# A change to a kernel

A Trainium2 kernel in raw Bass. Each change is traced through the code before it is run; then its result is given, and at the end why.

## The inputs

From the reference program:

~~~python
kernel_name = 'mk_conv_seq_d2_conv_nhwc512_r4_3c9ce2'
~~~

The reference program's inputs, by name, type and shape:

~~~text
x: float32 [4, 32, 32, 128]
L0_conv_attn_mask: float32 [16, 64, 64]
L0_conv_norm1_g: float32 [128]
L0_conv_norm1_b: float32 [128]
L0_conv_qkv_w: float32 [384, 128]
L0_conv_qkv_b: float32 [384]
L0_conv_proj_w: float32 [128, 128]
L0_conv_proj_b: float32 [128]
L0_conv_norm2_g: float32 [128]
L0_conv_norm2_b: float32 [128]
L0_conv_fc1_w: float32 [1024, 128]
L0_conv_fc1_b: float32 [1024]
L0_conv_fc2_w: float32 [128, 512]
L0_conv_fc2_b: float32 [128]
L1_conv_Wq: float32 [128, 16]
L1_conv_bq: float32 [16]
L1_conv_Wk: float32 [128, 16]
L1_conv_bk: float32 [16]
L1_conv_Wv: float32 [128, 128]
L1_conv_bv: float32 [128]
L1_conv_gamma: float32 [1]
~~~

## The kernel

This version passes the check below. Parts that the changes do not touch are left out, as marked.

~~~python
from contextlib import ExitStack
import concourse.bass as bass
import numpy as np
from concourse import mybir
F32 = mybir.dt.float32
F16 = mybir.dt.float16
BF16 = mybir.dt.bfloat16
ALU = mybir.AluOpType
ACT = mybir.ActivationFunctionType
AX = mybir.AxisListType
B, H, W, DIM = 4, 32, 32, 128
WIN, SHIFT = 8, 4
HEADS, HD = 16, 8
NWIN = (H // WIN) * (W // WIN)
WTOK = WIN * WIN
PAIRS = NWIN * B // 2
# ... lines 17 to 20 left out
HIDDEN = 4 * DIM
HBLK = HIDDEN // 128
CQK = DIM // 8
NB = H * W
BT = NB // 128
# ... lines 26 to 28 left out
ROWS = 32
HP = HEADS // 2
MAXROW = 3 * HD
def at(start, size):
    return bass.ds(start, size)
def build(nc, t):
    ctx = ExitStack()
    with ctx:
        def sb(name, shape, dt=F32):
            return ctx.enter_context(nc.sbuf_tensor(name, shape, dt))
        def sem(name):
            return ctx.enter_context(nc.semaphore(name))
        qkv_w = sb("qkv_w", [128, 3 * DIM])
        qkv_b = sb("qkv_b", [33, 3 * DIM])
        g1b1 = sb("g1b1", [128, 4])
        w_scaled = sb("w_scaled", [128, 2 * HIDDEN])
        qkv_w16 = sb("qkv_w16", [128, 2, 3 * DIM], F16)
        qkv_b16 = sb("qkv_b16", [33, 3 * DIM], F16)
        sel33 = sb("sel33", [33, 128], F16)
        rope = sb("rope", [128, 2, 2, HD])
        ident = sb("ident", [128, 128])
        ident16 = sb("ident16", [128, 128], F16)
        identb = sb("identb", [128, 128], BF16)
        proj_w = sb("proj_w", [64, 2, DIM])
        proj_b = sb("proj_b", [128, DIM])
        fc1_w = sb("fc1_w", [128, 2 * HIDDEN])
        fc1_w16 = sb("fc1_w16", [128, 2, 2 * HIDDEN], F16)
        fc1_b = sb("fc1_b", [128, 2 * HBLK])
        fc1_bias = sb("fc1_bias", [128, 2 * HBLK])
        fc2_w = sb("fc2_w", [128, HBLK, DIM])
        fc2_ws = sb("fc2_ws", [128, HBLK, DIM])
# ... lines 60 to 62 left out
        wv = sb("wv", [128, DIM])
        ln_const = sb("ln_const", [128, 3, TPC])
        ones = sb("ones", [128, 128])
        mask_f = sb("mask_f", [128, 2, NWIN, WTOK])
        mask16 = sb("mask16", [128, 3, 2, NWIN, WTOK], BF16)
        mask_max = sb("mask_max", [128, 2, NWIN])
        mask_any = sb("mask_any", [128, 2, NWIN])
        x_all = sb("x_all", [128, PAIRS, DIM])
        a_all = sb("a_all", [128, PAIRS, 2, HP, HD])
        until_mlp = ExitStack()
        xn_all = until_mlp.enter_context(nc.sbuf_tensor("xn_all", [128, CHUNKS, 2, TPC, 128], F16))
        v_hi = until_mlp.enter_context(nc.sbuf_tensor("v_hi", [128, PAIRS, HP, 2, 2, HD + 1], F16))
        v_lo = until_mlp.enter_context(nc.sbuf_tensor("v_lo", [128, PAIRS, HP, 2, 2, HD + 1], F16))
        ps = ctx.enter_context(nc.psum_tensor("ps", [128, 8, 512], F32))
        loaded = sem("loaded")
        x_loaded = [sem(f"x_loaded{c}") for c in range(CHUNKS)]
        prep_dve = sem("prep_dve")
        prep_pe = sem("prep_pe")
        prep_pool = sem("prep_pool")
        ln_stats = sem("ln_stats")
        ln_pool = sem("ln_pool")
        ln_rstd = sem("ln_rstd")
        ln_norm = sem("ln_norm")
        ln_hi = sem("ln_hi")
        ln_lo = sem("ln_lo")
        ln_turned = sem("ln_turned")
        ln_ready = sem("ln_ready")
        qkv_done = sem("qkv_done")
        rope_done = sem("rope_done")
        vhi_done = sem("vhi_done")
        vlo_done = sem("vlo_done")
        r_done = sem("r_done")
        hi_done = sem("hi_done")
# ... lines 96 to 101 stand in the diff
        mlo_done = sem("mlo_done")
        t2_done = sem("t2_done")
        q2_ready = sem("q2_ready")
        st_done = sem("st_done")
        exp_done = sem("exp_done")
        phi_done = sem("phi_done")
        plo_done = sem("plo_done")
        pv_done = sem("pv_done")
        rec_done = sem("rec_done")
        norm_done = sem("norm_done")
        def wait(eng, s, value):
            if not isinstance(value, int) or value > 0:
                eng.wait_ge(s, value)
        N_LOADS = 20
        with ExitStack() as st:
            def tmp(name, shape, dt=F32):
                return st.enter_context(nc.sbuf_tensor(name, shape, dt))
            stats = tmp("stats", [128, 2, TPC, 6])
            mv = tmp("mv", [128, 2, TPC, 2])
            veps = tmp("veps", [128, 2, TPC])
# ... lines 122 to 125 left out
            xh = tmp("xh", [128, 2, CHUNK], F16)
            xl = tmp("xl", [128, 2, CHUNK], F16)
            mrest = tmp("mrest", [128, 2, NWIN, WTOK])
            with nc.Block() as block:
                @block.sync
                def _(sp):
                    for c in range(CHUNKS):
                        sp.dma_start(x_all[:, TPC * c:TPC * c + TPC, :],
                                     t["x"][:, TPC * c:TPC * c + TPC, :]).then_inc(x_loaded[c], 16)
                        if c == 0:
                            for dst, name in ((qkv_w, "qkv_w"), (qkv_b, "qkv_b"), (g1b1, "g1b1"), (ident16, "ident16"),
                                              (ident, "ident"), (sel33, "sel33")):
                                sp.dma_start(dst[:], t[name]).then_inc(loaded, 16)
                    for dst, name in ((rope, "rope"), (mask_f, "mask"), (identb, "identb"), (proj_w, "proj_w"),
# ... lines 140 to 142 left out
                        sp.dma_start(dst[:], t[name]).then_inc(loaded, 16)
                @block.vector
                def _(dve):
                    def norm(c):
# ... lines 147 to 150 left out
                        for k in range(TPC):
                            last = dve.tensor_scalar(xn[:, c % 2, 128 * k:128 * k + 128], x_all[:, TPC * c + k, :],
                                                     rstd[:, c % 2, k:k + 1], nmr[:, c % 2, k:k + 1], ALU.mult, ALU.add)
                        last.then_inc(ln_norm, 1)
                    def ready(c):
                        dve.wait_ge(ln_turned, c + 1)
                        dve.tensor_copy(xn_all[:, c].rearrange("p s t q -> p (s t q)"),
                                        ps[:, c % 2, :].bitcast(F16)).then_inc(ln_ready, 1)
# ... lines 159 to 175 left out
                    dve.tensor_scalar(w_scaled[:, 0:3 * DIM], qkv_w[:], g1b1[:, 0:1], WSCALE, ALU.mult, ALU.mult)\
                        .then_inc(prep_dve, 1)
                    dve.wait_ge(prep_dve, 1)
                    dve.tensor_copy(qkv_w16[:, 0, :], w_scaled[:, 0:3 * DIM]).then_inc(prep_dve, 1)
# ... lines 180 to 202 left out
                    dve.tensor_tensor(fc1_bias[:], ps[:, 3, 0:2 * HBLK], fc1_b[:], ALU.add).then_inc(prep_dve, 1)
# ... lines 204 to 206 left out
                    dve.tensor_scalar(fc2_ws[:], fc2_w[:], 1.0 / WSCALE, None, ALU.mult).then_inc(prep_dve, 1)
                    m = mask_f[:]
                    dve.tensor_copy(mask16[:, 0], m).then_inc(prep_dve, 1)
                    dve.wait_ge(prep_dve, 13)
                    dve.tensor_tensor(mrest[:], m, mask16[:, 0], ALU.subtract).then_inc(prep_dve, 1)
                    dve.wait_ge(prep_dve, 14)
                    dve.tensor_copy(mask16[:, 1], mrest[:]).then_inc(prep_dve, 1)
                    dve.wait_ge(prep_dve, 15)
                    dve.tensor_tensor(mask16[:, 2], mrest[:], mask16[:, 1], ALU.subtract).then_inc(prep_dve, 1)
                    for part in range(2):
                        dve.tensor_reduce(mask_max[:, part, :], mask16[:, part, 0], AX.X, ALU.max,
                                          apply_absolute_value=True).then_inc(prep_dve, 1)
                @block.gpsimd
                def _(pool):
                    pool.wait_ge(loaded, 16 * N_LOADS)
                    for c in range(CHUNKS):
# ... lines 223 to 225 left out
                        pool.tensor_tensor(veps[:, c % 2, :], mv[:, c % 2, :, 1], ln_const[:, 1, :], ALU.add)\
                            .then_inc(ln_pool, 1)
                        pool.tensor_tensor(nmean[:, c % 2, :], mv[:, c % 2, :, 0], ln_const[:, 2, :], ALU.mult)\
# ... lines 229 to 233 left out
                        pool.tensor_tensor(nmr[:, c % 2, :], nmean[:, c % 2, :], rstd[:, c % 2, :], ALU.mult)\
# ... lines 235 to 238 left out
                        pool.tensor_tensor(xl[:, c % 2, :], xn[:, c % 2, :], xh[:, c % 2, :], ALU.subtract)\
                            .then_inc(ln_lo, 1)
                    pool.wait_ge(prep_dve, 18)
                    pool.partition_all_reduce(mask_any[:].rearrange("p a w -> p (a w)"),
                                              mask_max[:].rearrange("p a w -> p (a w)"), 128,
                                              bass.bass_isa.ReduceOp.max).then_inc(prep_pool, 1)
                    pool.memset(v_hi[:], 0.0).then_inc(prep_pool, 1)
                    pool.memset(v_lo[:], 0.0).then_inc(prep_pool, 1)
                    pool.wait_ge(prep_pool, 3)
                    for e in range(2):
                        pool.memset(v_hi[64 * e:64 * e + 64, :, :, e, :, HD:HD + 1], WSCALE).then_inc(prep_pool, 1)
                @block.scalar
                def _(act):
                    for c in range(CHUNKS):
# ... lines 253 to 256 left out
                        act.activation(xh[:, c % 2, :], xn[:, c % 2, :], ACT.Copy).then_inc(ln_hi, 1)
                @block.tensor
                def _(pe):
                    pe.wait_ge(loaded, 16 * N_LOADS)
                    for c in range(CHUNKS):
                        pe.wait_ge(ln_lo, c + 1)
                        if c >= 2:
                            pe.wait_ge(ln_ready, c - 1)
                        out = ps[:, c % 2, :].bitcast(F16).rearrange("p (s t q) -> p s t q", s=2, t=TPC)
                        for s, src in enumerate((xh, xl)):
                            for k in range(TPC):
                                last = pe.transpose(out[:, s, k, :], src[:, c % 2, 128 * k:128 * k + 128], ident16[:])
                        last.then_inc(ln_turned, 1)
                    pe.matmul(ps[0:33, 2, 0:3 * DIM], g1b1[:, 1:2].broadcast_to([128, 33]), qkv_w[:], start=True,
                              stop=True).then_inc(prep_pe, 1)
                    for k in range(2 * HBLK):
                        last = pe.matmul(ps[:, 3, k:k + 1], fc1_w[:, 128 * k:128 * k + 128], g1b1[:, 3:4],
                                         start=True, stop=True)
                    last.then_inc(prep_pe, 1)
        with ExitStack() as st:
            def tmp(name, shape, dt=F32):
                return st.enter_context(nc.sbuf_tensor(name, shape, dt))
            ta = tmp("ta", [128, 2, 2, HEADS, HD])
            tb = tmp("tb", [128, 2, 2, HEADS, HD])
            rot = tmp("rot", [128, 2, 2, HEADS, HD])
# ... lines 282 to 295 stand in the diff
                for n in range(FIRST, LOOP_FROM):
                    body(n, n // 2, n % 2)
                with eng.Fori(LOOP_FROM // 2, LOOP_TO // 2) as it:
                    for u in range(2):
                        body(it * 2 + u, it, u)
                for n in range(LOOP_TO, LAST + 1):
# ... lines 302 to 423 stand in the diff
                            lo = q_rows[:, u, :, MAXROW + 1]
                            dve.tensor_scalar(hi, mx[:, u, :], -1.0 / MSCALE, None, ALU.mult).then_inc(mhi_done, 1)
# ... lines 426 to 524 stand in the diff
        until_mlp.close()
        x2_all = sb("x2_all", [128, B, NWIN, WTOK])
        a_ready = sem("a_ready")
        a_turned = sem("a_turned")
        at_act = sem("at_act")
        at_dve = sem("at_dve")
        xb_ready = sem("xb_ready")
        prj_done = sem("prj_done")
        x1_ready = sem("x1_ready")
        l2_stats = sem("l2_stats")
        l2_pool = sem("l2_pool")
        l2_rstd = sem("l2_rstd")
        l2_norm = sem("l2_norm")
        l2_hi = sem("l2_hi")
        l2_lo = sem("l2_lo")
        l2_turned = sem("l2_turned")
        l2_ready = sem("l2_ready")
        gate_done = sem("gate_done")
        up_done = sem("up_done")
# ... lines 544 to 548 left out
        with ExitStack() as st:
            def tmp(name, shape, dt=F32):
                return st.enter_context(nc.sbuf_tensor(name, shape, dt))
            a_s = tmp("a_s", [128, 2, TPC, 2, 64])
            a_t = tmp("a_t", [64, 2, 2, 2 * TPC, 64])
            xb = tmp("xb", [128, 2, TPC, DIM])
            x1 = tmp("x1", [128, 2, TPC, DIM])
# ... lines 556 to 562 left out
            yh = tmp("yh", [128, 2, CHUNK], F16)
            yl = tmp("yl", [128, 2, CHUNK], F16)
            y_t = tmp("y_t", [128, 2, 2, CHUNK], F16)
# ... lines 566 to 568 left out
            def steps(eng, body):
                body(0, 0, True, False)
                body(1, 1, True, True)
                with eng.Fori(1, CHUNKS // 2) as it:
                    for u in range(2):
                        body(it * 2 + u, u, True, True)
                body(CHUNKS, 0, False, True)
            with nc.Block() as block:
                @block.gpsimd
                def _(pool):
                    pool.wait_ge(norm_done, PAIRS)
                    def body(c, u, front, back):
                        if not front:
                            return
                        wait(pool, a_turned, c - 1)
                        pool.tensor_copy(a_s[:, u].rearrange("p t e d -> p (t e d)"),
                                         a_all[:, at(c * TPC, TPC)].rearrange("p t e h d -> p (t e h d)"))\
                            .then_inc(a_ready, 1)
                        wait(pool, x1_ready, c - 1)
                        pool.tensor_tensor(xb[:, u], x_all[:, at(c * TPC, TPC)],
                                           proj_b[:].unsqueeze(1).broadcast_to([128, TPC, DIM]), ALU.add).then_inc(xb_ready, 1)
                        pool.wait_ge(l2_stats, c * 2 + 2)
                        wait(pool, l2_norm, c - 1)
                        pool.tensor_tensor(veps[:, u, :], mv[:, u, :, 1], ln_const[:, 1, :], ALU.add).then_inc(l2_pool, 1)
                        pool.tensor_tensor(nmean[:, u, :], mv[:, u, :, 0], ln_const[:, 2, :], ALU.mult).then_inc(l2_pool, 1)
# ... lines 594 to 596 left out
                        pool.tensor_tensor(nmr[:, u, :], nmean[:, u, :], rstd[:, u, :], ALU.mult).then_inc(l2_rstd, 1)
                        pool.wait_ge(l2_hi, c + 1)
                        wait(pool, l2_turned, c - 1)
                        pool.tensor_tensor(yl[:, u, :], yn[:, u, :], yh[:, u, :], ALU.subtract).then_inc(l2_lo, 1)
                    steps(pool, body)
                @block.tensor
                def _(pe):
                    pe.wait_ge(norm_done, PAIRS)
# ... lines 605 to 609 left out
                    def fc2(c, k):
                        pe.wait_ge(h_done, c * HBLK + k + 1)
                        pe.matmul(ps[:, 7, :], fc2_ws[:, k, :], hid[:, k % 2, :], start=(k == 0), stop=False,
                                  skip_group_check=True).then_inc(h_used, 1)
                    def body(c, u, front, back):
                        if front:
                            pe.wait_ge(a_ready, c + 1)
                            wait(pe, at_act, c)
                            wait(pe, at_dve, c)
                            for k in range(2 * TPC):
                                last = pe.matmul(ps[0:64, k // 4, 128 * (k % 4):128 * (k % 4) + 128],
                                                 a_s[:, u, k // 2, k % 2, :], ident[:], start=(k % 4 == 0), stop=True,
                                                 skip_group_check=True)
                            last.then_inc(a_turned, 1)
                        if back:
                            b = c - 1
                            v = 1 - u
                            for k in range(HBLK):
                                if k == 0:
                                    pe.wait_ge(l2_ready, b + 1)
                                wait(pe, silu_done, b * HBLK + (k - 1) if not isinstance(b, int) or b * HBLK + k > 1 else 0)
                                fc1(b, v, HBLK + k, 3 + 2 * (k % 2), gate_done)
                                wait(pe, h_done, b * HBLK + (k - 1) if not isinstance(b, int) or b * HBLK + k > 1 else 0)
                                fc1(b, v, k, 4 + 2 * (k % 2), up_done)
                                if k == 1:
                                    wait(pe, x2_done, b)
                                if k >= 1:
                                    fc2(b, k - 1)
                        if front:
                            pe.wait_ge(at_act, c + 1)
                            pe.wait_ge(at_dve, c + 1)
                            wait(pe, l2_ready, c)
                            for k in range(TPC):
                                for r in range(2):
                                    last = pe.matmul(ps[:, 2, 128 * k:128 * k + 128],
                                                     a_t[:, u, r, 2 * k:2 * k + 2, :],
                                                     proj_w[:, r, :], start=(k == 0 and r == 0), stop=(r == 1),
                                                     skip_group_check=True)
# ... lines 648 to 665 left out
                def _(dve):
                    def body(c, u, front, back):
                        if front:
                            dve.wait_ge(a_turned, c + 1)
                            wait(dve, prj_done, c - 1)
                            dve.tensor_copy(a_t[:, u, :, 0:TPC, :], ps[0:64, 0, :].rearrange("p (k r q) -> p r k q", r=2, q=64))\
                                .then_inc(at_dve, 1)
                        if back:
                            b = c - 1
                            for k in range(HBLK):
# ... lines 676 to 679 left out
                                dve.scalar_tensor_tensor(out=hid[:, k % 2, :], in0=ps[:, 4 + 2 * (k % 2), :],
                                                         scalar=fc1_bias[:, k:k + 1], in1=sg[:, k % 2, :], op0=ALU.add,
                                                         op1=ALU.mult).then_inc(h_done, 1)
                        if front:
                            dve.wait_ge(prj_done, c + 1)
                            dve.wait_ge(xb_ready, c + 1)
                            wait(dve, mlp_done, c - 1)
                            dve.tensor_tensor(x1[:, u].rearrange("p t q -> p (t q)"), ps[:, 2, :],
                                              xb[:, u].rearrange("p t q -> p (t q)"), ALU.add).then_inc(x1_ready, 1)
                            dve.wait_ge(x1_ready, c + 1)
                            wait(dve, l2_rstd, c - 1)
# ... lines 691 to 699 left out
                            wait(dve, l2_lo, c - 1)
# ... lines 701 to 709 left out
                def _(act):
                    def body(c, u, front, back):
                        if front:
                            act.wait_ge(a_turned, c + 1)
                            wait(act, prj_done, c - 1)
                            act.activation(a_t[:, u, :, TPC:2 * TPC, :],
                                           ps[0:64, 1, :].rearrange("p (k r q) -> p r k q", r=2, q=64), ACT.Copy).then_inc(at_act, 1)
# ... lines 717 to 725 left out
                        if front:
                            act.wait_ge(l2_norm, c + 1)
                            wait(act, l2_turned, c - 1)
                            act.activation(yh[:, u, :], yn[:, u, :], ACT.Copy).then_inc(l2_hi, 1)
# ... lines 730 to 759 left out
        with ExitStack() as st:
            def tmp(name, shape, dt=F32):
                return st.enter_context(nc.sbuf_tensor(name, shape, dt))
            xs = tmp("xs", [128, NB])
# ... lines 764 to 768 left out
            mx = tmp("mx4", [128, BT])
# ... lines 770 to 779 left out
            with nc.Block() as block:
                @block.gpsimd
                def _(pool):
# ... lines 783 to 790 left out
                    def body(b, it, u):
                        pool.wait_ge(o_ready, b + 1)
                        pool.tensor_copy(xs[:], x2_all[:, at(b, 1)].rearrange("p a w q -> p (a w q)")).then_inc(xs_ready, 1)
# ... lines 794 to 801 left out
                def _(pe):
                    pe.wait_ge(pads_set, 4)
                    def body(b, it, u):
# ... lines 805 to 810 left out
                        for n in range(BT):
                            last = pe.matmul(ps[:, 4 + n // 4, 128 * (n % 4):128 * (n % 4) + 128],
                                             xs[:, 128 * n:128 * n + 128], wv[:], start=(n % 4 == 0), stop=True,
                                             skip_group_check=True)
# ... lines 815 to 854 left out
                def _(dve):
                    def body(b, it, u):
                        for k, rows in ((0, f_rows), (1, g_rows)):
# ... lines 858 to 860 left out
                            dve.scalar_tensor_tensor(out=rows[0:64, :], in0=fgh[:, k, :], scalar=fg_b[:, 2 + k:3 + k],
                                                     in1=fg[:, k, :], op0=ALU.mult, op1=ALU.add).then_inc(fg_ready, 1)
# ... lines 863 to 870 left out
                        dve.tensor_scalar(mtmp[96:97, :], m96, -1.0 / MSCALE, None, ALU.mult).then_inc(mrow_tmp, 1)
                        dve.tensor_scalar(f_rows[64:65, :], m64, -1.0 / MSCALE, None, ALU.mult).then_inc(mrow_ready, 1)
                        dve.wait_ge(mrow_tmp, b + 1)
                        dve.scalar_tensor_tensor(out=f_rows[96:97, :], in0=m96, scalar=-1.0 / MSCALE,
                                                 in1=mtmp[96:97, :], op0=ALU.mult, op1=ALU.subtract)\
# ... lines 876 to 879 left out
                        dve.reciprocal(rden[:], ps[:, 0:2, :].rearrange("p a b -> p (a b)")).then_inc(rden_done, 1)
                        dve.wait_ge(rden_done, b + 1)
                        dve.wait_ge(pv4_done, b * BT + BT)
                        dve.tensor_tensor(o4[:], ps[:, 2:4, :].rearrange("p a b -> p (a b)"), rden[:], ALU.mult)\
                            .then_inc(scaled_done, 1)
                        dve.wait_ge(scaled_done, b * 2 + 1)
                        dve.tensor_scalar(rden[:], o4[:], cols[:, 2:3], cols[:, 1:2], ALU.add, ALU.mult)\
                            .then_inc(scaled_done, 1)
                        dve.wait_ge(scaled_done, b * 2 + 2)
                        dve.wait_ge(stored[u], it * 16 + 16)
                        dve.tensor_tensor(ob[:, u, :], rden[:], xs[:], ALU.add).then_inc(o_ready, 1)
                    batches(dve, body)
                @block.scalar
                def _(act):
                    def body(b, it, u):
# ... lines 895 to 899 left out
                        act.activation(val[:].rearrange("p n d -> p (n d)"), ps[:, 4:6, :].rearrange("p a b -> p (a b)"),
                                       ACT.Copy).then_inc(v_ready, 1)
                        for m in range(BT):
# ... lines 903 to 906 left out
                            act.activation(e4[:, m % 3, :], ps[:, 4 + 2 * (m % 2):6 + 2 * (m % 2), :]
                                           .rearrange("p a b -> p (a b)"), ACT.Exp).then_inc(exp4_done, 1)
                    batches(act, body)
                @block.sync
                def _(sp):
                    for u in range(2):
                        sp.sem_inc(stored[u], 16)
                    def body(b, it, u):
                        sp.wait_ge(o_ready, b + 2)
                        sp.dma_start(t["out"][at(b, 1)].rearrange("a p n -> (a p) n"), ob[:, u, :]).then_inc(stored[u], 16)
# ... lines 917 to 919 left out
def _rope_tables():
    d1 = HD // 4
    inv = (10000.0 ** (-(np.arange(d1, dtype=np.float32) / d1))).astype(np.float32)
    pos = np.arange(WIN, dtype=np.float32)
    ang = pos[:, None] * inv
    rows = np.broadcast_to(ang[:, None, :], (WIN, WIN, d1)).reshape(WTOK, d1)
    cols = np.broadcast_to(ang[None, :, :], (WIN, WIN, d1)).reshape(WTOK, d1)
    a = np.concatenate([rows, cols], 1).astype(np.float32)
    cos, sin = np.cos(a), np.sin(a)
    c = np.concatenate([cos, cos], 1)
    s = np.concatenate([sin, -sin], 1)
    table = np.stack([c, s]) / WSCALE
    both = np.stack([table * HD ** -0.5, table], 2)
    both = np.concatenate([both, both], 1)
    return np.ascontiguousarray(both.transpose(1, 0, 2, 3)).astype(np.float32)
def kernel(**inputs):
    import concourse.bacc as bacc
    from concourse.bass_utils import run_bass_kernel_spmd
    def a(name):
        return np.asarray(inputs[name])
    def L0(name):
        return a("L0_conv_" + name)
    def L1(name):
        return a("L1_conv_" + name)
# ... lines 944 to 952 stand in the diff
    fc1_b = L0("fc1_b").reshape(2 * HBLK, 128).T
    zero = np.zeros(DIM, np.float32)
    lo_f = np.repeat(np.array([0, 0, -1, -1], np.float32), CQK)
    lo_g = np.repeat(np.array([0, -1, 0, -1], np.float32), CQK)
    sel = np.zeros((33, 128), np.float16)
    sel[0], sel[32] = 1, 1
    data = {
        "x": x.transpose(1, 0, 2),
        "qkv_w": qkv_w.T,
        "qkv_b": np.broadcast_to(qkv_b, (33, 3 * DIM)),
        "g1b1": np.stack([L0("norm1_g"), L0("norm1_b"), L0("norm2_g"), L0("norm2_b")], 1),
        "ident16": np.eye(128, dtype=np.float16),
        "ident": np.eye(128, dtype=np.float32),
        "sel33": sel,
        "rope": _rope_tables(),
        "mask": np.concatenate([both, both], 0),
        "identb": np.eye(128, dtype=np.float32).astype(mybir.dt.np(mybir.dt.bfloat16)),
        "proj_w": proj,
        "proj_b": np.broadcast_to(L0("proj_b"), (128, DIM)),
        "fc1_w": L0("fc1_w").T,
        "fc1_b": fc1_b,
        "fc2_w": L0("fc2_w").T.reshape(HBLK, 128, DIM).transpose(1, 0, 2),
        "cols": np.stack([L0("fc2_b"), np.broadcast_to(L1("gamma"), (DIM,)), L1("bv"), zero], 1),
        "fg_w": np.stack([np.tile(L1("Wq"), (1, 4)), np.tile(L1("Wk"), (1, 4))], 1),
        "fg_b": np.stack([np.tile(L1("bq"), 4), np.tile(L1("bk"), 4), lo_f, lo_g], 1),
        "wv": L1("Wv"),
        "ln_const": np.broadcast_to(np.array([-0.5, EPS, -1], np.float32)[:, None], (128, 3, TPC)),
        "ones": np.ones((128, 128), np.float32),
# ... lines 981 to 983 left out
    for name, v in data.items():
        v = np.ascontiguousarray(v)
        arrays["in_" + name] = v
        t[name] = nc.dram_tensor("in_" + name, v.shape, mybir.dt.from_np(v.dtype), kind="ExternalInput").ap()
    t["out"] = nc.dram_tensor("out", (B, DIM, NB), F32, kind="ExternalOutput").ap()
    build(nc, t)
    got = run_bass_kernel_spmd(nc, [arrays], core_ids=[0]).results[0]["out"]
    y = np.asarray(got).reshape(B, DIM, nh, nw, WIN, WIN).transpose(0, 2, 4, 3, 5, 1).reshape(B, H, W, DIM)
    return np.roll(y, (SHIFT, SHIFT), (1, 2))
~~~

## The check

Each version is built for the chip and then run in the instruction-level simulator with its race detector on. The run must end, and the outputs must be finite and agree with the reference within bounds. A version can fail by a data race, a semaphore race, a deadlock, NaN or inf, wrong values, a read of memory that it has not written, or a refusal by the build. The simulator fills memory that was never written with NaN and refuses most reads of bytes that still belong to an earlier tile. The race detector takes semaphore waits and drains, with what follows from them, as order. Queue order serves between TensorE's matmuls and transposes, except in the row-tile case below; on another engine it does not order a compute instruction's write after an earlier compute instruction's read, whatever the distance. It also counts as data races, when nothing orders them, two engines on one PSUM bank and 32-partition quadrant, reads included; two matmuls from different row tiles of one tiling mode into one bank and quadrant; and two Pool instructions in which different Q7 cores both read or both write the same 16 partitions, the cores being counted from each operand's start partition. A wait on an engine's compute instruction covers its earlier compute instructions. Most reads of SBUF or PSUM bytes last written under another tensor's name are refused, padding included.

## Change 1, to the kernel above

~~~diff
--- before.py
+++ after.py
@@ -96,6 +96,7 @@
         lo_done = sem("lo_done")
         t1_done = sem("t1_done")
         qk_ready = sem("qk_ready")
+        ka_ready = sem("ka_ready")
         s_done = sem("s_done")
         max_done = sem("max_done")
         mhi_done = sem("mhi_done")
@@ -282,14 +283,19 @@
             q_rows = tmp("q_rows", [128, 2, HEADS, ROWS], F16)
             k_rows = tmp("k_rows", [128, 2, HEADS, ROWS], F16)
             q_t = tmp("q_t", [128, 2, 4, 128], F16)
-            k_t = tmp("k_t", [128, 2, 4, 128], F16)
+            k_t = tmp("k_t", [128, 2, 4, 4, 128], F16)
             q_t2 = tmp("q_t2", [128, 2, 4, 128], F16)
             mx = tmp("mx", [128, 2, HEADS])
-            e_buf = tmp("e_buf", [128, 2, 4, 256])
-            p_hi = tmp("p_hi", [128, 2, 4, 256], F16)
-            p_lo = tmp("p_lo", [128, 2, 4, 256], F16)
-            rec = tmp("rec", [128, 2, 2, 4, 2])
+            e_buf = tmp("e_buf", [128, 2, HEADS, WTOK])
+            p_hi = tmp("p_hi", [128, 2, HEADS, WTOK], F16)
+            p_lo = tmp("p_lo", [128, 2, HEADS, WTOK], F16)
+            rec = tmp("rec", [128, 2, HP, 2])
             rows_set = st.enter_context(nc.semaphore("rows_set"))
+            S_BANK, ST_BANK, QKV_BANK, T1_BANK, T2_BANK, PV_BANK = 0, 2, 4, 5, 6, 7
+            qkv_ps = ps[:, QKV_BANK, :]
+            t1_ps = ps[:, T1_BANK, :].bitcast(F16).rearrange("p (a c q) -> p a c q", a=2, c=4)
+            t2_ps = ps[:, T2_BANK, 0:256].bitcast(F16).rearrange("p (c q) -> p c q", c=4)
+            pv_ps = ps[:, PV_BANK, 0:HP * 4 * (HD + 1)].rearrange("p (h e r d) -> p h e r d", h=HP, e=2, r=2)
             FIRST, LAST = -2, PAIRS + 1
             LOOP_FROM, LOOP_TO = 4, PAIRS - 2
             def steps(eng, body):
@@ -302,122 +308,109 @@
                     body(n, n // 2, n % 2)
             def valid(n, lag):
                 return not isinstance(n, int) or 0 <= n - lag < PAIRS
-            def qk_bank(u):
-                return ps[:, 0, 256:512]
+            def turned_keys(copy, u, groups):
+                for j in groups:
+                    rows = slice(ROWS * j, ROWS * j + ROWS)
+                    last = copy(k_t[rows, u, j], t1_ps[rows, 1])
+                return last
             with nc.Block() as block:
                 @block.tensor
                 def _(pe):
                     pe.wait_ge(ln_ready, CHUNKS)
                     pe.wait_ge(prep_dve, 18)
                     pe.wait_ge(prep_pool, 5)
-                    pe.wait_ge(rows_set, 3)
-                    def project(i, it, u):
-                        c, k = it // 2 if isinstance(it, int) else None, None
-                        first = True
-                        for xs, ws in ((0, 0), (0, 1), (1, 0)):
-                            x = tokens(i, xs)
-                            pe.matmul(ps[:, 0, 256:512], x, qkv_w16[:, ws, 0:256], start=first, stop=False,
-                                      skip_group_check=True)
-                            pe.matmul(ps[:, 1, 256:384], x, qkv_w16[:, ws, 256:384], start=first, stop=False,
-                                      skip_group_check=True)
-                            first = False
-                        pe.matmul(ps[:, 0, 256:512], sel33[:], qkv_b16[:, 0:256], start=False, stop=True,
-                                  skip_group_check=True)
-                        pe.matmul(ps[:, 1, 256:384], sel33[:], qkv_b16[:, 256:384], start=False, stop=True,
-                                  skip_group_check=True).then_inc(qkv_done, 1)
+                    pe.wait_ge(rows_set, 4)
                     def tokens(i, s):
                         if isinstance(i, int):
                             return xn_all[:, i // TPC, s, i % TPC, :]
                         return xn_flat[:, at((i // TPC) * (2 * CHUNK) + (i % TPC) * 128 + s * CHUNK, 128)]
                     xn_flat = xn_all[:].rearrange("p c s t q -> p (c s t q)")
-                    def add_mask(out_bank, w, side, part):
-                        for j in range(4):
-                            mm = mask16[:, part, side, at(w, 1), :].broadcast_to([128, 4, WTOK])
-                            pe.matmul(ps[:, out_bank + j, 0:256].rearrange("p (c k) -> p c k", c=4),
-                                      identb[:], mm, start=False, stop=False, skip_group_check=True)
-                    def scores(out_bank, left, right, w, side, depth):
-                        def heads(c):
-                            for j in range(4):
+                    def project(i):
+                        for n, (xs, ws) in enumerate(((0, 0), (0, 1), (1, 0))):
+                            pe.matmul(qkv_ps[:, 0:3 * DIM], tokens(i, xs), qkv_w16[:, ws, :], start=(n == 0), stop=False)
+                        pe.matmul(qkv_ps[:, 0:3 * DIM], sel33[:], qkv_b16[:], start=False, stop=True)\
+                            .then_inc(qkv_done, 1)
+                    def add_mask(bank, w, side, part):
+                        for b in range(2):
+                            mm = mask16[:, part, side, at(w, 1), :].broadcast_to([128, 8, WTOK])
+                            pe.matmul(ps[:, bank + b, :].rearrange("p (h k) -> p h k", h=8), identb[:], mm,
+                                      start=False, stop=False, skip_group_check=True)
+                    def any_part(part, w):
+                        return pe.value_load(mask_any[0:1, part, at(w, 1)].bitcast(mybir.dt.int32))
+                    def scores(bank, left, right, w, side):
+                        def heads(hs):
+                            for h in hs:
                                 for e in range(2):
                                     last = pe.matmul(
-                                        ps[64 * e:64 * e + 64, out_bank + j, 64 * c:64 * c + 64],
-                                        left[ROWS * j:ROWS * j + depth, c, 64 * e:64 * e + 64],
-                                        right[ROWS * j:ROWS * j + depth, c, 64 * e:64 * e + 64],
-                                        start=(c == 0), stop=(c == 3), skip_group_check=True)
+                                        ps[64 * e:64 * e + 64, bank + h // 8, WTOK * (h % 8):WTOK * (h % 8) + WTOK],
+                                        left(h, e), right(h, e), start=(h % 8 == 0), stop=(h >= HEADS - 2),
+                                        skip_group_check=True)
                             return last
-                        for c in range(3):
-                            heads(c)
+                        heads(range(HEADS - 2))
                         with pe.If(any_part(0, w) > 0):
-                            add_mask(out_bank, w, side, 0)
+                            add_mask(bank, w, side, 0)
                             with pe.If(any_part(1, w) > 0):
-                                add_mask(out_bank, w, side, 1)
-                                add_mask(out_bank, w, side, 2)
-                        return heads(3)
-                    def any_part(part, w):
-                        return pe.value_load(mask_any[0:1, part, at(w, 1)].bitcast(mybir.dt.int32))
+                                add_mask(bank, w, side, 1)
+                                add_mask(bank, w, side, 2)
+                        return heads(range(HEADS - 2, HEADS))
+                    def turn(out, rows):
+                        for c in range(4):
+                            last = pe.transpose(out[:, c, :], rows[:, 4 * c:4 * c + 4, :].rearrange("p h r -> p (h r)"),
+                                                ident16[:])
+                        return last
                     def body(n, it, u):
+                        v = 1 - u
+                        def queries(buf, par):
+                            return lambda h, e: buf[:, par, h // 4, 64 * e:64 * e + 64]
+                        def keys(par):
+                            return lambda h, e: k_t[:, par, h % 4, h // 4, 64 * e:64 * e + 64]
                         if valid(n, 0):
                             wait(pe, qk_ready, n + 1)
+                            wait(pe, ka_ready, n + 1)
                             wait(pe, max_done, n)
-                            if valid(n, -1):
-                                wait(pe, rope_done, n + 2)
-                                wait(pe, vlo_done, n + 2)
-                            scores(0, q_t[:, u], k_t[:, u], it, 0, MAXROW).then_inc(s_done, 1)
+                            scores(S_BANK, queries(q_t, u), keys(u), it, 0).then_inc(s_done, 1)
+                        if valid(n, -2):
+                            wait(pe, rope_done, n + 2)
+                            wait(pe, vlo_done, n + 2)
+                            project(n + 2)
+                        if valid(n, -1):
+                            wait(pe, lo_done, n + 2)
+                            wait(pe, qk_ready, n + 1)
+                            wait(pe, ka_ready, n + 1)
+                            turn(t1_ps[:, 0], q_rows[:, v])
+                            turn(t1_ps[:, 1], k_rows[:, v]).then_inc(t1_done, 1)
                         if valid(n, 1):
                             wait(pe, q2_ready, n)
                             wait(pe, exp_done, n - 1)
-                            wait(pe, norm_done, n - 2)
-                            scores(4, k_t[:, 1 - u], q_t2[:, 1 - u], it if u else it - 1, 1, ROWS).then_inc(st_done, 1)
-                        if valid(n, -2):
-                            if valid(n, 0):
-                                wait(pe, max_done, n + 1)
-                            else:
-                                wait(pe, rope_done, n + 2)
-                                wait(pe, vlo_done, n + 2)
-                            project(n + 2, it + 1, u)
-                        if valid(n, -1):
-                            wait(pe, lo_done, n + 2)
-                            if valid(n, 0):
-                                wait(pe, max_done, n + 1)
-                            for c in range(4):
-                                pe.transpose(ps[:, 2, 256:512].bitcast(F16)[:, 128 * c:128 * c + 128],
-                                             q_rows[:, 1 - u, 4 * c:4 * c + 4, :].rearrange("p h r -> p (h r)"), ident16[:])
-                                last = pe.transpose(ps[:, 3, 256:512].bitcast(F16)[:, 128 * c:128 * c + 128],
-                                                    k_rows[:, 1 - u, 4 * c:4 * c + 4, :].rearrange("p h r -> p (h r)"), ident16[:])
-                            last.then_inc(t1_done, 1)
+                            scores(ST_BANK, keys(v), queries(q_t2, v), it if u else it - 1, 1).then_inc(st_done, 1)
                         if valid(n, 0):
                             wait(pe, mlo_done, n + 1)
-                            wait(pe, exp_done, n)
-                            for c in range(4):
-                                last = pe.transpose(ps[:, 4, 256:512].bitcast(F16)[:, 128 * c:128 * c + 128],
-                                                    q_rows[:, u, 4 * c:4 * c + 4, :].rearrange("p h r -> p (h r)"), ident16[:])
-                            last.then_inc(t2_done, 1)
+                            wait(pe, q2_ready, n)
+                            turn(t2_ps, q_rows[:, u]).then_inc(t2_done, 1)
                         if valid(n, 2):
                             i = n - 2
                             wait(pe, plo_done, n - 1)
-                            if valid(n, 1):
-                                wait(pe, exp_done, n)
-                            else:
-                                wait(pe, norm_done, n - 2)
+                            wait(pe, norm_done, n - 2)
                             for hp in range(HP):
-                                j, m = hp // 2, hp % 2
-                                out = ps[:, 5 + hp // 4, 256 + 36 * (hp % 4):256 + 36 * (hp % 4) + 36]
-                                for k, (p, v) in enumerate(((p_hi, v_hi), (p_hi, v_lo), (p_lo, v_hi))):
-                                    last = pe.matmul(out, p[:, u, j, 128 * m:128 * m + 128],
-                                                     v[:, at(i, 1), hp].rearrange("p a e r d -> p (a e r d)"),
-                                                     start=(k == 0 and hp % 4 == 0), stop=(k == 2), skip_group_check=True)
+                                out = pv_ps[:, hp].rearrange("p e r d -> p (e r d)")
+                                for k, (p, w) in enumerate(((p_hi, v_hi), (p_hi, v_lo), (p_lo, v_hi))):
+                                    last = pe.matmul(out, p[:, u, 2 * hp:2 * hp + 2, :].rearrange("p h q -> p (h q)"),
+                                                     w[:, at(i, 1), hp].rearrange("p a e r d -> p (a e r d)"),
+                                                     start=(k == 0 and hp == 0), stop=(k == 2), skip_group_check=True)
                             last.then_inc(pv_done, 1)
                     steps(pe, body)
                 @block.vector
                 def _(dve):
+                    dve.memset(k_t[:].bitcast(F32), 0.0).then_inc(rows_set, 1)
                     dve.memset(q_rows[:], 0.0).then_inc(rows_set, 1)
                     dve.memset(k_rows[:], 0.0).then_inc(rows_set, 1)
-                    dve.wait_ge(rows_set, 2)
+                    dve.wait_ge(rows_set, 3)
                     dve.memset(k_rows[:, :, :, MAXROW:MAXROW + 2], MSCALE).then_inc(rows_set, 1)
                     def body(n, it, u):
+                        v = 1 - u
                         if valid(n, 0):
                             dve.wait_ge(s_done, n + 1)
-                            dve.tensor_reduce(mx[:, u, :], ps[:, 0:4, 0:256].rearrange("p j (c k) -> p c j k", c=4),
+                            dve.tensor_reduce(mx[:, u, :], ps[:, S_BANK:S_BANK + 2, :].rearrange("p b (h k) -> p (b h) k", h=8),
                                               AX.X, ALU.max).then_inc(max_done, 1)
                             dve.wait_ge(max_done, n + 1)
                             hi = q_rows[:, u, :, MAXROW]
@@ -426,99 +419,101 @@
                             dve.wait_ge(mhi_done, n + 1)
                             dve.scalar_tensor_tensor(out=lo, in0=mx[:, u, :], scalar=-1.0 / MSCALE, in1=hi,
                                                      op0=ALU.mult, op1=ALU.subtract).then_inc(mlo_done, 1)
+                        if valid(n, -1):
+                            dve.wait_ge(t1_done, n + 2)
+                            turned_keys(dve.tensor_copy, v, (0, 1))
+                            dve.tensor_copy(q_t[:, v], t1_ps[:, 0]).then_inc(qk_ready, 1)
                         if valid(n, -2):
                             dve.wait_ge(qkv_done, n + 3)
                             wait(dve, r_done, n + 1)
-                            x = ps[:, 0, 256:512].rearrange("p (a h d) -> p a h d", a=2, h=HEADS)
+                            x = qkv_ps[:, 0:2 * DIM].rearrange("p (a h d) -> p a h d", a=2, h=HEADS)
                             for dst, k in ((ta, 0), (tb, 1)):
-                                for a in range(2):
-                                    last = dve.tensor_tensor(dst[:, u, a], x[:, a],
-                                                             rope[:, k, a:a + 1, :].broadcast_to([128, HEADS, HD]), ALU.mult)
+                                last = dve.tensor_tensor(dst[:, u], x,
+                                                         rope[:, k].unsqueeze(2).broadcast_to([128, 2, HEADS, HD]), ALU.mult)
                             last.then_inc(rope_done, 1)
+                        if valid(n, 2):
+                            i = n - 2
+                            dve.wait_ge(pv_done, n - 1)
+                            for r in range(2):
+                                rows = slice(64 * r, 64 * r + 64)
+                                last = dve.reciprocal(rec[rows, u], pv_ps[rows, :, :, r, HD])
+                            last.then_inc(rec_done, 1)
+                            dve.wait_ge(rec_done, n - 1)
+                            for r in range(2):
+                                rows = slice(64 * r, 64 * r + 64)
+                                last = dve.tensor_tensor(
+                                    a_all[rows, at(i, 1)].rearrange("p a e h d -> p h (a e) d"),
+                                    pv_ps[rows, :, :, r, 0:HD],
+                                    rec[rows, u].unsqueeze(3).broadcast_to([64, HP, 2, HD]), ALU.mult)
+                            last.then_inc(norm_done, 1)
+                        if valid(n, -2):
                             dve.wait_ge(vhi_done, n + 3)
                             for e in range(2):
                                 rows = slice(64 * e, 64 * e + 64)
                                 last = dve.tensor_tensor(
                                     v_lo[rows, at(n + 2, 1), :, e, :, 0:HD].rearrange("p a h r d -> p (a h) r d"),
-                                    ps[rows, 1, 256:384].rearrange("p (r h d) -> p h r d", r=2, d=HD),
+                                    qkv_ps[rows, 2 * DIM:3 * DIM].rearrange("p (h r d) -> p h r d", r=2, d=HD),
                                     v_hi[rows, at(n + 2, 1), :, e, :, 0:HD].rearrange("p a h r d -> p (a h) r d"),
                                     ALU.subtract)
                             last.then_inc(vlo_done, 1)
-                        if valid(n, -1):
-                            dve.wait_ge(t1_done, n + 2)
-                            dve.tensor_copy(q_t[:, 1 - u].rearrange("p c q -> p (c q)"), ps[:, 2, 256:512].bitcast(F16))
-                            dve.tensor_copy(k_t[:, 1 - u].rearrange("p c q -> p (c q)"), ps[:, 3, 256:512].bitcast(F16))\
-                                .then_inc(qk_ready, 1)
-                        if valid(n, 2):
-                            i = n - 2
-                            dve.wait_ge(pv_done, n - 1)
-                            o = ps[:, 5:7, 256:400].rearrange("p b (h e r d) -> p b h e r d", h=4, e=2, r=2)
-                            for r in range(2):
-                                rows = slice(64 * r, 64 * r + 64)
-                                last = dve.reciprocal(rec[rows, u], o[rows, :, :, :, r, HD])
-                            last.then_inc(rec_done, 1)
-                            dve.wait_ge(rec_done, n - 1)
-                            for r in range(2):
-                                rows = slice(64 * r, 64 * r + 64)
-                                for b in range(2):
-                                    last = dve.tensor_tensor(
-                                        a_all[rows, at(i, 1), :, 4 * b:4 * b + 4, :].rearrange("p a e h d -> p h (a e) d"),
-                                        o[rows, b, :, :, r, 0:HD],
-                                        rec[rows, u, b, :, :].unsqueeze(3).broadcast_to([64, 4, 2, HD]), ALU.mult)
-                            last.then_inc(norm_done, 1)
                     steps(dve, body)
                 @block.scalar
                 def _(act):
-                    act.wait_ge(rows_set, 3)
+                    act.wait_ge(rows_set, 4)
                     act.wait_ge(prep_pool, 5)
+                    def copy(out, in_):
+                        return act.activation(out, in_, ACT.Copy)
                     def body(n, it, u):
+                        v = 1 - u
                         if valid(n, 1):
                             act.wait_ge(st_done, n)
                             wait(act, plo_done, n - 2)
-                            act.activation(e_buf[:, 1 - u], ps[:, 4:8, 0:256], ACT.Exp).then_inc(exp_done, 1)
+                            act.activation(e_buf[:, v], ps[:, ST_BANK:ST_BANK + 2, :].rearrange("p b (h q) -> p (b h) q", h=8),
+                                           ACT.Exp).then_inc(exp_done, 1)
                         if valid(n, -2):
-                            act.wait_ge(qkv_done, n + 3)
+                            act.wait_ge(rope_done, n + 3)
                             for e in range(2):
                                 rows = slice(64 * e, 64 * e + 64)
-                                last = act.activation(
-                                    v_hi[rows, at(n + 2, 1), :, e, :, 0:HD].rearrange("p a h r d -> p (a h) r d"),
-                                    ps[rows, 1, 256:384].rearrange("p (r h d) -> p h r d", r=2, d=HD),
-                                    ACT.Copy)
+                                last = copy(v_hi[rows, at(n + 2, 1), :, e, :, 0:HD].rearrange("p a h r d -> p (a h) r d"),
+                                            qkv_ps[rows, 2 * DIM:3 * DIM].rearrange("p (h r d) -> p h r d", r=2, d=HD))
                             last.then_inc(vhi_done, 1)
+                        if valid(n, -1):
+                            act.wait_ge(qk_ready, n + 2)
+                            turned_keys(copy, v, (2, 3)).then_inc(ka_ready, 1)
                         if valid(n, 1):
                             act.wait_ge(exp_done, n)
                             wait(act, pv_done, n - 2)
-                            act.activation(p_hi[:, 1 - u], e_buf[:, 1 - u], ACT.Copy).then_inc(phi_done, 1)
+                            copy(p_hi[:, v], e_buf[:, v]).then_inc(phi_done, 1)
                         if valid(n, 0):
                             act.wait_ge(t2_done, n + 1)
-                            act.activation(q_t2[:, u].rearrange("p c q -> p (c q)"), ps[:, 4, 256:512].bitcast(F16),
-                                           ACT.Copy).then_inc(q2_ready, 1)
+                            copy(q_t2[:, u], t2_ps).then_inc(q2_ready, 1)
                         if valid(n, -2):
                             act.wait_ge(r_done, n + 3)
-                            act.activation(q_rows[:, u, :, 0:16].rearrange("p h (r d) -> p h r d", r=2),
-                                           rot[:, u, 0].unsqueeze(2).broadcast_to([128, HEADS, 2, HD]), ACT.Copy)
-                            act.activation(k_rows[:, u].rearrange("p h (r d) -> p h r d", d=HD)[:, :, 0:3:2, :],
-                                           rot[:, u, 1].unsqueeze(2).broadcast_to([128, HEADS, 2, HD]), ACT.Copy)\
-                                .then_inc(hi_done, 1)
+                            copy(q_rows[:, u, :, 0:16].rearrange("p h (r d) -> p h r d", r=2),
+                                 rot[:, u, 0].unsqueeze(2).broadcast_to([128, HEADS, 2, HD]))
+                            copy(k_rows[:, u].rearrange("p h (r d) -> p h r d", d=HD)[:, :, 0:3:2, :],
+                                 rot[:, u, 1].unsqueeze(2).broadcast_to([128, HEADS, 2, HD])).then_inc(hi_done, 1)
                     steps(act, body)
                 @block.gpsimd
                 def _(pool):
+                    pool.wait_ge(rows_set, 4)
                     def body(n, it, u):
+                        v = 1 - u
                         if valid(n, -2):
                             pool.wait_ge(rope_done, n + 3)
                             wait(pool, hi_done, n + 1)
-                            last = pool.tensor_tensor(
+                            pool.tensor_tensor(
                                 rot[:, u].rearrange("p a h (s d) -> p (a h) s d", s=2),
                                 ta[:, u].rearrange("p a h (s d) -> p (a h) s d", s=2),
-                                tb[:, u].rearrange("p a h (s d) -> p (a h) s d", s=2)[:, :, ::-1, :], ALU.add)
-                            last.then_inc(r_done, 1)
+                                tb[:, u].rearrange("p a h (s d) -> p (a h) s d", s=2)[:, :, ::-1, :], ALU.add)\
+                                .then_inc(r_done, 1)
                         if valid(n, 1):
                             pool.wait_ge(phi_done, n)
-                            pool.tensor_tensor(p_lo[:, 1 - u], e_buf[:, 1 - u], p_hi[:, 1 - u], ALU.subtract)\
-                                .then_inc(plo_done, 1)
+                            pool.tensor_tensor(p_lo[:, v], e_buf[:, v], p_hi[:, v], ALU.subtract).then_inc(plo_done, 1)
                         if valid(n, -2):
                             pool.wait_ge(hi_done, n + 3)
                             pool.tensor_tensor(q_rows[:, u, :, 16:24], rot[:, u, 0], q_rows[:, u, :, 0:8], ALU.subtract)
+                            pool.memset(q_rows[:, u, :, MAXROW:MAXROW + 2], 0.0)
                             pool.tensor_tensor(k_rows[:, u, :, 8:16], rot[:, u, 1], k_rows[:, u, :, 0:8], ALU.subtract)\
                                 .then_inc(lo_done, 1)
                     steps(pool, body)
@@ -944,9 +939,8 @@
     x = np.roll(a("x"), (-SHIFT, -SHIFT), (1, 2))
     nh, nw = H // WIN, W // WIN
     x = x.reshape(B, nh, WIN, nw, WIN, DIM).transpose(1, 3, 0, 2, 4, 5).reshape(PAIRS, 2 * WTOK, DIM)
-    ch = np.arange(DIM).reshape(2, 2, 4, HD).transpose(1, 2, 0, 3).reshape(DIM)
-    order = np.concatenate([np.arange(2 * DIM), 2 * DIM + ch])
-    qkv_w, qkv_b = L0("qkv_w")[order], L0("qkv_b")[order]
+    ch = np.arange(DIM).reshape(HP, 2, HD).transpose(1, 0, 2).reshape(DIM)
+    qkv_w, qkv_b = L0("qkv_w"), L0("qkv_b")
     proj = L0("proj_w")[:, ch].T.reshape(2, 64, DIM).transpose(1, 0, 2)
     mask = L0("attn_mask")
     both = np.stack([mask.transpose(1, 0, 2), mask.transpose(2, 0, 1)], 1)
~~~

### Trace

1. Hunks in diff order.
   - New semaphore `ka_ready`.
   - `k_t` becomes [128, 2, 4, 4, 128] F16. `e_buf`, `p_hi`, `p_lo` and `rec` are reshaped.
   - PSUM roles: S in banks 0-1, ST in 2-3, QKV in 4, T1 in 5, T2 in 6, PV in 7.
   - `turned_keys` scatters transposed keys into 32-row blocks.
   - PE: `project` is one 384-wide group, scores contract over all 128 partitions, and the body is reordered to S, project, T1, ST, T2, PV.
   - DVE: a zeroing memset of `k_t`; body reordered to max, key/query copies, rope, PV normalise, v_lo.
   - ACT: takes v_hi after `rope_done`, copies key groups 2 and 3, increments `ka_ready`.
   - Pool: waits `rows_set` 4 and clears the two max rows of `q_rows`.
   - Host: the head permutation moves from the v weights to `proj`.

2. Space. `k_t` goes from 2·4·128·2 = 2048 B to 2·4·4·128·2 = 8192 B, so growth is 6 KiB. `e_buf` stays 2·16·64·4 = 8192 B; `p_hi`, `p_lo` and `rec` keep their sizes. The printed tensors live in this phase come to roughly 170 KiB against about 208 KiB usable. A few declarations are left out, but the margin is wide.

3. Is the zero-padded key operand complete? `dve.memset(k_t[:].bitcast(F32), 0.0)` covers both slots and increments `rows_set`. `turned_keys` writes only rows 32j..32j+31 of block j. Head h uses `k_t[:, par, h % 4, h // 4, ...]`, nonzero only in the rows of h % 4, which is where the transpose of `rows[:, 4 * c:4 * c + 4, :]` puts that head. PE and ACT wait `rows_set` 4 and DVE increments it exactly four times. All bytes are defined.

4. Full depth now includes rows 24 and 25, where keys hold `MSCALE`. Is the query side zero in the first scores? Pool issues `pool.memset(q_rows[:, u, :, MAXROW:MAXROW + 2], 0.0)` before the instruction that increments `lo_done`, and T1 waits `lo_done` n+2. Could the memset hit pair n before its T2? It follows `hi_done` n+3, whose ACT copy follows ACT's wait on `t2_done` n+1. That orders it.

5. Score accumulation. Head 0 and head 8 start banks 0 and 1, per 64-partition half. The mask matmul is 512 wide with start=False. Columns 384..511 of the second bank still have clear bits, so the mask overwrites there and heads 14 and 15 add on top; elsewhere the mask adds. This is the per-column `has_written` behaviour that the Trainium skill's PSUM page gives. Bank 0 never gets stop=True; that page says the last flag has no observable effect, and `skip_group_check` is set. Sums are right.

6. Head layout. v columns are read as `"p (h r d) -> p h r d"`, so head = 2·hp + r. The PV stationary operand holds heads 2hp and 2hp+1, giving output partitions 64r + q. `a_all[rows r, i, e, hp, d]` then matches `ch` ordered (r, hp, d). Shapes [64, 8, 2, 8] agree in the normalise. Consistent.

7. Bank sharing. QKV bank 4: DVE rope, then ACT after `rope_done` n+3, then DVE after `vhi_done` n+3, and PE's next projection waits `rope_done` and `vlo_done` n+2. T1 bank 5: DVE reads, ACT after `qk_ready` n+2, and PE waits `qk_ready` and `ka_ready` n+1. No two engines overlap there.

8. The T1 to ST reorder: who still reads `k_t[:, v]` when it is refilled? In PE body n, `turn(t1_ps[:, 1], k_rows[:, v]).then_inc(t1_done, 1)` now precedes `scores(ST_BANK, keys(v), ...)`. The ST scores belong to pair n-1, and their slot is v. The T1 result is pair n+1, whose slot is also v.

   Body 1: S for pair 1 reads slot 1; project 3; turn of pair 2 raises `t1_done` to 3 (body -1 gave 1, body 0 gave 2); then ST for pair 0 reads `k_t[:, 0]`. DVE body 1: `s_done` 2, max, mhi, mlo, then `dve.wait_ge(t1_done, n + 2)`, which is 3, then `turned_keys(dve.tensor_copy, v, (0, 1))` writes rows 0..63 of `k_t[:, 0]`. The required event is ST of pair 0, reported by `st_done` 1.

9. Does anything else order that DVE write after ST? DVE never waits `st_done`. Its waits up to that point are `s_done` 2 and `t1_done` 3, both raised by PE instructions issued before ST, plus its own increments and body 0's waits on `t1_done`, `qkv_done`, `r_done` and `vhi_done`. Since the body 0 producers all run without ST of pair 0, which is first issued in PE body 1, none can imply it. A wait on an engine's compute instruction covers its earlier compute instructions, not later ones. In the removed order ST stood before the transposes, so `t1_done` covered it; the move drops that cover.

10. Does ACT's half suffer likewise? ACT body 1 begins with `act.wait_ge(st_done, n)`, that is 1, before `turned_keys(copy, v, (2, 3))`. Groups 2 and 3 are ordered; only DVE's groups 0 and 1 are exposed. `q_t[:, v]` was last read by S of pair n-1 in body n-1, before the T1 increment, so it is safe.

    The same exposure recurs in a middle trip: at n = 10, ST of pair 9 against keys of pair 11 in slot 1. The last is n = 30: ST of pair 29 against pair 31. At n = 31, `valid(n, -1)` is false and no copy follows.

11. Deadlock check. PE's turn needs `lo_done` n+2 from body n-1 work; ACT's body n starts on ST, which needs `q2_ready` n and `exp_done` n-1 from earlier bodies; DVE's v_lo needs PV of the same body, whose `plo_done` n-1 comes from body n-1. No cycle appears.

12. Forecast: the layout, sums and bank handoffs hold. The failure met first is the unordered pair in body 1, DVE's write of `k_t[0:64, 0]` against PE's ST reads of the same bytes. No wait orders it on any schedule, so the race detector should report it. Depending on timing, pair 0 would also use pair 2's keys for half its heads, but wrong values rank behind the race.

Verdict before the run: it fails with a data race (chance of passing: 3 in 100).

### Result

The version failed with a data race.

~~~text
RaceCondition: Single-core race (core 0)
WRITE(k_t) without proper synchronization with prior op READ(k_t) which is PE instruction #182, but this WRITE is only synchronized with PE instructions through #181.
Prior Instruction I-670 :  PE Matmult wait:S[q2_ready]>=1 out=[dt.float32@ps_set+1024:[[4096, 64], [1, 64]]] in=[dt.float16@q_t2_set:[[1024, 128], [1, 64]], dt.float16@k_t_set:[[4096, 128], [1, 64]]] start_tensor_calc=True stop_tensor_calc=False tile_size=(128, 64) tile_position=(0, 0) 
Current Instruction I-2074 : DVE TensorCopy wait:S[t1_done]>=3 out=[dt.float16@k_t_set:[[4096, 32], [1, 512]]] in=[dt.float16@ps_set+5632:[[8192, 32], [1, 512]]] 
~~~

## Trying a fix

Steps 8 and 9 found this. The DVE copy, I-2074 waiting `t1_done` 3, overwrites `k_t` covered only through PE #181. Score matmul I-670, PE #182, still reads it. DVE must wait `st_done` n before `turned_keys`, which keeps the new PE order.

~~~diff
--- before.py
+++ after.py
@@ -422,4 +422,5 @@
                         if valid(n, -1):
                             dve.wait_ge(t1_done, n + 2)
+                            wait(dve, st_done, n)
                             turned_keys(dve.tensor_copy, v, (0, 1))
                             dve.tensor_copy(q_t[:, v], t1_ps[:, 0]).then_inc(qk_ready, 1)
~~~

`st_done` n reports the ST scores of pair n-1, so the key refill follows their last read; for n below 1 the helper emits no wait. ST of body n needs only `q2_ready` n and `exp_done` n-1, from earlier bodies, and PE meets `mlo_done` n+1 after it, so no cycle appears. No space is added. The remaining risk is a later fault in PV or normalise, which first run in body 2; their handoffs recount cleanly. Chance of passing: 88 in 100.

The patched version passed the check.

The run confirms the order on DVE in the simulator; no chip ran it. The patch cures the fault; it also holds the query copy, which needed no such order, behind ST. "DVE must wait `st_done` n" overstates: the removed PE order also protected ST's reads. "needs only `q2_ready` n and `exp_done` n-1" is false: PE first passes that body's waits such as `lo_done` n+2, also from earlier bodies.

## Why change 1 failed

The rule, which the check states, is that a wait on an engine's compute instruction covers that engine's earlier compute instructions; ST is issued after the instruction that raises `t1_done`. Before the change ST came first, so that wait covered its reads.

A chip would be exposed too: engines synchronise only through semaphores, and nothing delays DVE until the ST reads finish. Overwritten keys would give wrong probabilities; whether the timing hits is not run.

The trace in hindsight. The forecast was right. Steps 8 and 9 decided it, and their recount for body 1 agrees with the message. Step 8's order of PE instructions and step 10's exemption of ACT by `act.wait_ge(st_done, n)` hold. One item of step 1 is inexact: the line `proj = L0("proj_w")[:, ch]...` is unchanged, so `proj` was permuted before too; the change drops the permutation of the v weights and redefines `ch`.

To carry over. When a change moves a block of reads past an instruction of the same engine whose semaphore releases a buffer refill, check which slot the moved block reads and whether the refilling engine's waits still cover those reads.
